# A change to a kernel

A Trainium2 kernel in raw Bass. Each change is traced through the code before it is run; then its result is given, and at the end why.

## The inputs

From the reference program:

~~~python
kernel_name = 'mk_recurrent_d1_jaxref_r4_062429'
_drawn_inputs = setup_inputs
def setup_inputs(seed: int=0):
    np.random.seed(seed)
    _w = jnp.asarray
    def _L0_attn_setup():
        import jax, jax.numpy as jnp
        import numpy as np
        DIM = 256
        NUM_HEADS = 16
        DIM_HEAD = DIM // NUM_HEADS
        NORM = DIM_HEAD ** (-0.5)
        key = jax.random.key(seed)
        k0, k1, k2, k3 = jax.random.split(key, 4)
        B, N = (2, 512)
        x = jax.random.normal(k0, (B, N, DIM), dtype=jnp.float32)
        Wq = jax.random.normal(k1, (NUM_HEADS, DIM_HEAD, DIM_HEAD), dtype=jnp.float32) * DIM_HEAD ** (-0.5)
        Wp = jax.random.normal(k2, (DIM, DIM), dtype=jnp.float32) * DIM ** (-0.5)
        bp = jax.random.normal(k3, (DIM,), dtype=jnp.float32) * 0.01
        return {'x': x, 'Wq': Wq, 'Wp': Wp, 'bp': bp}
    _L0_attn_in = _L0_attn_setup()
    def _L0_ffn_setup():
        import jax, jax.numpy as jnp
        import numpy as np
        import math
        BETA = 0.9
        THRESHOLD = 1.0
        NUM_STEPS = 5
        ALPHA = 2.0
        @jax.custom_vjp
        def spike_fn(u):
            return (u > 0).astype(u.dtype)
        def _spike_fwd(u):
            return (spike_fn(u), u)
        def _spike_bwd(u, g):
            s = jnp.pi / 2.0 * ALPHA * u
            return (g * (ALPHA / 2.0) / (1.0 + s * s),)
        spike_fn.defvjp(_spike_fwd, _spike_bwd)
        key = jax.random.key(seed)
        k1, k2, k3 = jax.random.split(key, 3)
        n_embd = 256
        x = jax.random.normal(k1, (4, 512, n_embd), dtype=jnp.float32)
        W_fc = jax.random.normal(k2, (4 * n_embd, n_embd), dtype=jnp.float32) / math.sqrt(n_embd)
        W_proj = jax.random.normal(k3, (n_embd, 4 * n_embd), dtype=jnp.float32) / math.sqrt(4 * n_embd)
        return {'x': x, 'W_fc': W_fc, 'W_proj': W_proj}
    _L0_ffn_in = _L0_ffn_setup()
    _d = {'L0_attn_x': _L0_attn_in['x'], 'L0_attn_Wq': _L0_attn_in['Wq'], 'L0_attn_Wp': _L0_attn_in['Wp'], 'L0_attn_bp': _L0_attn_in['bp'], 'L0_ffn_W_fc': _L0_ffn_in['W_fc'], 'L0_ffn_W_proj': _L0_ffn_in['W_proj']}
    _x0 = _d['L0_attn_x']
    _d['L0_attn_x'] = jax.random.normal(jax.random.fold_in(jax.random.key(seed), 1), (16, 1024, 256), dtype=_x0.dtype)
    del _x0
    return _d
def setup_inputs(seed=0):
    import zlib
    import numpy as np
    out = dict(_drawn_inputs(seed))
    spreads = {}
    factors = {'L0_attn_bp': 8.0}
    for name, (base, spread) in spreads.items():
        noise = np.random.default_rng([zlib.crc32(name.encode()), seed]).standard_normal(out[name].shape)
        drawn = base * np.exp(spread * noise) if base else spread * noise
        out[name] = jnp.asarray(drawn.astype(out[name].dtype))
    for name, factor in factors.items():
        out[name] = (out[name] * factor).astype(out[name].dtype)
    return out
~~~

## The kernel

This version passes the check below. Parts that the changes do not touch are left out, as marked.

~~~python
from contextlib import ExitStack
from concourse import mybir
FP32 = mybir.dt.float32
FP16 = mybir.dt.float16
BF16 = mybir.dt.bfloat16
INT32 = mybir.dt.int32
ALU = mybir.AluOpType
ACT = mybir.ActivationFunctionType
AX = mybir.AxisListType
B, N, D = 16, 1024, 256
H, DH = 16, 16
F = 4 * D
P = 128
TT = N // P
KD = D // P
KF = F // P
HALF = 512
NH = N // HALF
G = 4
NG = H // G
UNITS = NH * NG
STEPS = UNITS * TT
STRIP = P // G
ROUND = 2
LAG = 7
BLOCKS = {0: 3, 3: 4, 7: 3, 10: 3, 13: 3}
SHARE = [3, 4, 3, 3, 3]
TURNS = [(2 * TT * unit + at, length) for unit in range(UNITS) for at, length in BLOCKS.items()]
LAP = 2
AHEAD = 4
BASES = (0, 64)
ROWS = 64 + 49
LN_EPS = 1e-5
BETA, THRESHOLD, SPIKE_STEPS = 0.9, 1.0, 5
QS = 1024.0
SCORE_SCALE = 4.0 / (QS * QS)
TWO_CROW = 0x6C006C00
CROW = 4096.0
SHIFT = 15.5
R2MAX = 130.0
XS = 1024.0
WS = 4096.0
HS = 64.0
RS = 1024.0
WMAX = 15.0
W2MAX = 3.5
def spike_thresholds():
    import numpy as np
    def count(y):
        mem, spikes = np.float32(0), 0
        for _ in range(SPIKE_STEPS):
            reset = np.float32(mem - np.float32(THRESHOLD) > 0)
            mem = np.float32(np.float32(np.float32(BETA) * mem) + y) - reset * np.float32(THRESHOLD)
            spikes += int(mem - np.float32(THRESHOLD) > 0)
        return spikes
    found = []
    for k in range(1, SPIKE_STEPS + 1):
        low, high = 0, int(np.float32(64.0).view(np.int32))
        while high - low > 1:
            mid = (low + high) // 2
            low, high = (low, mid) if count(np.int32(mid).view(np.float32)) >= k else (mid, high)
        found.append(float(np.int32(high).view(np.float32)))
    return found
FC, Y, PROJ, XT, Q, C = "fc", "y", "proj", "xt", "q", "c"
COUNT = {FC: KF * NH, Y: TT // 2, PROJ: TT // 2, XT: KD * NH, Q: KD * NH, C: NH}
PREP = [(XT, k) for k in range(4)] + [(Q, k) for k in range(4)] + [(C, k) for k in range(2)]
TAIL = [(PROJ, k) for k in range(2, 4)]
BANK = {FC: [k % KF % 3 for k in range(16)], Y: [1, 2, 1, 2], PROJ: [2, 0, 2, 0], XT: [0, 0, 2, 0], Q: [0, 2, 2, 1], C: [1, 0]}
TERMS = ((0, 0), (0, 1), (1, 0))
PIECES = {FC: 6, Y: 48, PROJ: 12}
COLUMNS = {FC: 2, Y: 1, PROJ: 1}
PLAIN = [(XT, 2, 0, 0), (XT, 3, 1, 0), (Q, 0, 1, -1), (Q, 1, 3, 0), (Q, 2, 3, -1), (Q, 3, 5, 0), (C, 0, 5, -1), (C, 1, 7, 0)]
def prep_groups(exact):
    return [group for group in PREP if not (exact and group[0] == C)]
def prep_bank(n):
    return n % 3
def bank_of(kind, k, first):
    return (k + 2) % 3 if first and kind == FC and k < KF else BANK[kind][k]
def stretches(first, last):
    return (0, 4, 16, 29, 40) if first else (0, 9, 18, 27, 36) if last else (0, 9, 18, 31, 40)
def streams(first, last):
    early = [[(0, FC, k) for k in range(1, 8)] + [(-1, PROJ, 2), (-1, PROJ, 3)],
             [(0, FC, k) for k in range(8)] + [(-1, PROJ, 2)]]
    second = [[(0, Y, 0), (0, FC, 8), (0, Y, 1)], [(-1, PROJ, 3), (0, Y, 1), (0, Y, 0)]]
    if first:
        early = [[(0, FC, k) for k in range(AHEAD, KF)], [None] + [(0, FC, k) for k in range(AHEAD, KF - 1)]]
        second = [[(0, Y, 0), (0, FC, 8), (0, Y, 1)], [(0, FC, 7), (0, Y, 1), (0, Y, 0)]]
    return [(early, [12] * len(early[0])), (second, [60, 48]),
            ([[(0, FC, k) for k in range(9, 16)] + [(0, PROJ, 0), (0, PROJ, 1)], [(0, FC, k) for k in range(8, 16)] + [(0, PROJ, 0)]], [12] * 9),
            ([[(0, Y, 2), None if last else (1, FC, 0), (0, Y, 3)], [(0, PROJ, 1), (0, Y, 3), (0, Y, 2)]], [60, 48])]
def slot_starts(begin, end, lengths):
    share = [SHARE[i % len(BLOCKS)] for i in range(begin, end)]
    at, slot, starts = 0, begin, []
    for n, length in enumerate(lengths):
        upto = max(slot + 1, begin + round((at + length) / sum(lengths) * (end - begin)))
        own = share[slot - begin:upto - begin]
        starts += [(at + length * sum(own[:i]) / sum(own), slot + i) for i in range(upto - slot)]
        at, slot = at + length, upto
    return starts
def plan(first, last, exact):
    slots, ends = [[] for _ in TURNS], {}
    begins = stretches(first, last)
    for n, (pair, lengths) in enumerate(streams(first, last)):
        if not pair[0]:
            continue
        starts = slot_starts(begins[n], begins[n + 1], lengths)
        pieces = []
        for rows, groups in enumerate(pair):
            at = 0
            for group in groups:
                if group is None:
                    at += 12
                    continue
                kind = group[1]
                for i in range(PIECES[kind]):
                    pieces.append((at, rows, group, i))
                    at += COLUMNS[kind]
        opened = {pair[1][0]}
        for at, rows, group, i in sorted(pieces):
            kind = group[1]
            slot = [index for start, index in starts if start <= at + 1e-6][-1]
            own = [other for other in pieces if other[2] == group]
            later = group in opened or any(other[0] < at - COLUMNS[kind] * i for other in own if other[1] != rows)
            if exact:
                if i == PIECES[kind] - 1 and later:
                    slots[slot].append(group + (None, 0, True, True))
            else:
                slots[slot].append(group + (rows, i, not later, later))
            if i == PIECES[kind] - 1 and later:
                ends[group] = slot + 0.99
        if last:
            continue
        whole = []
        if n == 1:
            whole = [(XT, k, (6 if first else 10) + k) for k in range(2)]
        if n == 2:
            at = [[index for start, index in starts if 12 * half - 1e-6 <= start < 12 * half + 12 - 1e-6] for half in range(9)]
            whole = [(kind, k, at[half][which]) for kind, k, half, which in PLAIN]
        for kind, k, slot in whole:
            if not (exact and kind == C):
                slots[slot].append((1, kind, k, None, 0, True, True))
                ends[(1, kind, k)] = slot + 0.98
    if exact:
        for pieces in slots:
            pieces.sort(key=lambda piece: piece[2] if piece[1] == Y else 0)
    ahead = [(0, FC, k) for k in range(AHEAD)] if first else []
    for group in ahead:
        ends[group] = -1.0 + 0.1 * group[2]
    return ahead, slots, ends
def placed(first, last, at):
    usual, own = stretches(False, False), stretches(first, last)
    n = max(n for n in range(4) if usual[n] <= at)
    return own[n] + (at - usual[n]) * (own[n + 1] - own[n]) / (usual[n + 1] - usual[n])
class Signals:
    def __init__(self, sem, way):
        self.x_in = sem(f"{way}_x_in")
        self.x_again = sem(f"{way}_x_again")
        self.out_done = sem(f"{way}_out_done")
        self.q_out = sem(f"{way}_q_out")
        self.c_out = sem(f"{way}_c_out")
        self.scored = sem(f"{way}_scored")
        self.pv_done = sem(f"{way}_pv_done")
        self.exp_done = sem(f"{way}_exp_done")
        self.xhi_set = sem(f"{way}_xhi_set")
        self.xnt_set = sem(f"{way}_xnt_set")
        self.y_set = sem(f"{way}_y_set")
        self.th_set = sem(f"{way}_th_set")
        self.stat_set = sem(f"{way}_stat_set")
        self.aggr_set = sem(f"{way}_aggr_set")
        self.xn_set = sem(f"{way}_xn_set")
        self.relu_set = sem(f"{way}_relu_set")
        self.hhi_set = sem(f"{way}_hhi_set")
        self.fc_taken = self.hhi_set if way == "bounded" else self.relu_set
        self.qhi_set = sem(f"{way}_qhi_set")
        self.qlo_set = sem(f"{way}_qlo_set")
        self.c_set = sem(f"{way}_c_set")
        self.min_set = sem(f"{way}_min_set")
        self.cnt_link = sem(f"{way}_cnt_link")
        self.gate_set = sem(f"{way}_gate_set")
# ... lines 180 to 198 left out
        self.stack_in = [sem(f"{way}_stack_in{g}") for g in range(NG)]
        self.half_done = {kind: sem(f"{way}_half_{kind}") for kind in PIECES}
        self.pe_done = {kind: sem(f"{way}_pe_{kind}") for kind in COUNT}
def build(nc, x, wq_t, wq_e, wp_s, bp, wfc_t, wfc_rows, wproj_t, consts, q_scratch, c_scratch, q_own_scratch,
# ... lines 203 to 207 left out
    with ctx:
        def sb(name, shape, dtype):
            return ctx.enter_context(nc.sbuf_tensor(name, shape, dtype))
        def sem(name):
            return ctx.enter_context(nc.semaphore(name))
        w_fc = sb("w_fc", [P, KD, F], FP32)
        w_proj = sb("w_proj", [P, KF, D], FP32)
        w_p = sb("w_p", [P, NG // 2, D], FP32)
        w_q = sb("w_q", [P, KD, P], FP32)
# ... lines 217 to 238 left out
        NE = 4 * ROUND
# ... lines 240 to 245 left out
        r_squared = sb("r_squared", [P, HALF], FP32)
        h_t = sb("h_t", [P, KF, HALF], FP32)
        y_sb = sb("y_sb", [P, 2, HALF], FP32)
        def halves(tensor):
            flat = tensor[:, :, :].rearrange("p a b -> p (a b)").bitcast(FP16)
            return flat.rearrange("p (s a b) -> p s a b", s=2, a=tensor.shape[1])
# ... lines 252 to 267 left out
        scores = [ctx.enter_context(nc.psum_tensor(f"scores{i}", [P, 2, HALF], FP32)) for i in range(2)]
        acc = ctx.enter_context(nc.psum_tensor("acc", [P, HALF], FP32))
        aux = [ctx.enter_context(nc.psum_tensor(f"aux{i}", [P, HALF], FP32)) for i in range(3)]
# ... lines 271 to 287 left out
        def wait(eng, semaphore, value):
            if not (isinstance(value, int) and value <= 0):
                eng.wait_ge(semaphore, value)
        def wait_apart(eng, semaphore, value):
            wait(eng, semaphore, value)
            eng.nop(nofuse=True)
        def emptied(s, kind, b, k):
            return {FC: (s.fc_taken, b * 16 + (k + 1)), Y: (s.y_set, b * 4 + (k + 1)), PROJ: (s.s_set, b * 4 + (k + 1)),
                    XT: (s.xnt_set, b * 4 + (k + 1)), Q: (s.qlo_set, b * 4 + (k + 1)), C: (s.c_set, b * 2 + (k + 1))}[kind]
        def stack_parts(odd, at):
            parts, base = q_scratch.rearrange("(i w) s e n -> w s e i n", w=2)[odd], BASES[odd]
            return [(stack[base + row:base + row + DH, at, :], parts[part, :, at, :])
                    for stack, order in ((key_stack, (0, 0, 1)), (query_stack, (0, 1, 0))) for row, part in zip((0, 16, 33), order)]
        block = ctx.enter_context(nc.Block())
        def batches(eng, body):
            body(0, 0, True, False)
            with nc.Fori(1, B - LAP, LAP, engines=(eng.engine,), hint_back_edge=True) as b:
                for n in range(LAP):
                    body(b + n, (1 + n) % 2, False, False)
            body(B - 1, (B - 1) % 2, False, True)
        def in_general(eng, run):
            eng.wait_ge(bounded.out_done, B * 32 + 16)
            eng.wait_ge(flag_set, 1)
            beyond = eng.value_load(flag[0:1, 0:1], min_val=0, max_val=1)
            with eng.If(beyond > 0):
                run(general, True)
        @block.sync
        def _(sp):
# ... lines 316 to 328 left out
            def run(s, exact):
                stack_loads = 16 * (4 if exact else 14)
                def load_x(b):
                    wait_apart(sp, s.pe_done[XT], b * 4)
                    wait_apart(sp, s.vones_set, b * 4)
                    sp.dma_start(x_tok[:, :, :], x_v[b, :, :, :]).then_inc(s.x_in, 16)
# ... lines 335 to 367 left out
                def store_out(b, half):
                    sp.wait_ge(s.comb_set, b * 4 + (2 * half + 2))
                    sp.dma_start(out_v[b, :, 4 * half:4 * half + 4, :], x_out[:, :, :]).then_inc(s.out_done, 16)
                def load_again(b, half):
                    wait(sp, s.out_done, b * 32 + 16 * half)
                    sp.dma_start(x_out[:, :, :], x_v[b, :, 4 * half:4 * half + 4, :]).then_inc(s.x_again, 16)
                def place_max(b):
                    sp.wait_ge(s.max_set, b * 129 + 129)
                    sp.dma_start(max_scratch, row_max_t).then_inc(s.max_out, 16)
                    wait_apart(sp, s.max_out, b * 16 + 16)
                    wait(sp, s.scored, b * 128)
                    for half in range(NH):
                        for odd, base in enumerate(BASES):
                            sp.dma_start(q_rows[half][base + 32:base + 33, :, :],
                                         max_scratch.rearrange("(a i w s t) n -> w s a i (t n)", a=1, w=2, i=H // 2, s=NH)[odd, half]) \
                                .then_inc(s.max_in, 16)
                def load_checks():
                    sp.wait_ge(s.pe_done[XT], B * 4)
                    sp.wait_ge(s.vones_set, B * 4)
                    sp.dma_start(fc_rows[:, :, :], wfc_rows.rearrange("(k p) d -> p k d", p=P)).then_inc(checks_in, 16)
                    sp.dma_start(proj_again[:, :, :], wproj_t).then_inc(checks_in, 16)
                def collect_bound():
                    sp.wait_ge(used_set, 12)
                    sp.dma_start(bound_scratch, used_most[:, :]).then_inc(flag_out, 16)
                    sp.wait_ge(flag_out, 16)
                    sp.dma_start(used_all, bound_scratch.rearrange("p a -> a p")).then_inc(flag_in, 16)
# ... lines 394 to 434 left out
        def _(pe):
            def run(s, exact):
                def product(out, a, b, first=True, last=True):
                    for n, (x, y) in enumerate(TERMS):
                        ins = nc.tensor.matmul(out, a(x), b(y), start=first and n == 0, stop=last and n == 2)
                    return ins
                def half_piece(b, parity, kind, k, rows, i, begins, ends, bank):
                    here = slice(64 * rows, 64 * rows + 64)
                    x, y = TERMS[i % 3]
# ... lines 444 to 462 left out
                def tail_pair(k, pair):
                    for t in range(2):
                        col = (2 * k + t) % 4 * P
                        ins = product(aux[BANK[PROJ][k]][:, t * D:(t + 1) * D], lambda x: res16[:, x, 1, pair, col:col + P],
                                      lambda x: w_p16[:, x, pair, :], pair == 0 and t == 0, pair == 1 and t == 1)
                    return ins
                def half_ready(b, kind, k):
                    return s.half_done[kind], b * COUNT[kind] + (k + 1 - (AHEAD if kind == FC else 0))
# ... lines 471 to 555 left out
                def score(bank, head, half, j):
                    base, at = BASES[head % 2], head // 2
                    if not exact:
                        return nc.tensor.matmul(bank, key_stack[base:base + 49, at, j * P:(j + 1) * P],
                                                query_stack[base:base + 49, at, half * HALF:(half + 1) * HALF], start=True, stop=True)
                    nc.tensor.matmul(bank, q_rows[j // 4][base:base + DH, at, j % 4 * P:(j % 4 + 1) * P],
                                     q_rows[half][base:base + DH, at, :], start=True, stop=False)
                    return nc.tensor.matmul(bank, pick_max[base:base + 33, :], q_rows[half][base:base + 33, at, :], start=False, stop=True)
                def score_tile(b, tile):
                    unit, j = tile // (2 * TT), tile // 2 % TT
                    half, g = unit // NG, unit % NG
                    if tile % (2 * TT) == 0 and half == 0 and not exact:
                        pe.wait_ge(s.stack_in[g], b * 224 + 224)
                    wait(pe, s.exp_done, b * 128 + (tile - 1))
                    for n in range(2):
                        ins = score(scores[tile % 2][:, n, :], G * g + 2 * (tile % 2) + n, half, j)
                    ins.then_inc(s.scored, 1)
# ... lines 573 to 594 left out
                def body(b, parity, first, last):
# ... lines 596 to 603 left out
                    else:
                        holder = {0: (0, FC, 0), 1: (-1, Y, 2), 2: (-1, Y, 3)}
                    def bank_free(group):
                        offset, kind, k = group
                        bank = bank_of(kind, k, first and offset == 0)
                        before, of, which = holder[bank]
                        pe.wait_ge(*emptied(s, of, b + before, which))
                        holder[bank] = group
                        return aux[bank]
                    def side(piece):
# ... lines 614 to 624 left out
                        if ends and i == 0:
                            pe.wait_ge(*half_ready(b + offset, kind, k))
                        ins = half_piece(b + offset, (parity + offset) % 2, kind, k, rows, i, begins, ends, bank)
                        if ends and i == PIECES[kind] - 1:
# ... lines 629 to 660 left out
                for (kind, k), free in zip(TAIL, ((s.y_set, B * 4), (s.s_set, (B - 1) * 4 + 2))):
# ... lines 662 to 664 left out
                    else:
                        pe.wait_ge(s.res_set, B * 8)
                        tail_pair(k, 1).then_inc(s.pe_done[PROJ], 1)
            run(bounded, False)
            in_general(pe, run)
        @block.scalar
        def _(act):
            def run(s, exact):
                def x_hi(k, bank):
                    chunk, half = k % 2, k // 2
                    act.wait_ge(s.pe_done[XT], k + 1)
                    nc.scalar.activation(xn_t16[0][:, 0, chunk, half * HALF:(half + 1) * HALF], bank[:, :], ACT.Copy,
                                         scale=XS).then_inc(s.xhi_set, 1)
                def tanh(b, k):
                    act.wait_ge(s.cnt_link, b * 20 + (k + 1) * 5)
                    nc.scalar.activation(y_sb[:, k % 2, :], cnt[:, k, :], ACT.Tanh, scale=0.5 / SPIKE_STEPS).then_inc(s.th_set, 1)
                if not exact:
                    act.wait_ge(wq_in, H * 16)
# ... lines 683 to 692 left out
                def relu_ahead(k):
                    act.wait_ge(s.pe_done[FC], k + 1)
                    wait(act, s.h_set, k - 1)
                    nc.scalar.activation(r[:, k % 2, :], aux[bank_of(FC, k, True)][:, :], ACT.Relu, scale=HS ** 0.5 / (XS * WS)).then_inc(s.relu_set, 1)
                if not exact:
                    act.wait_ge(folded, 1)
# ... lines 699 to 726 left out
        def _(dve):
# ... lines 728 to 735 left out
            def run(s, exact):
                def ln_stats(b, t):
                    if t == 0:
                        dve.wait_ge(s.x_in, b * 16 + 16)
                        wait(dve, s.xn_set, b * 8)
                    nc.vector.bn_stats(stats[:, t, :], x_tok[:, t, :]).then_inc(s.stat_set, 1)
                    if t == TT - 1:
                        wait_apart(dve, s.rstd_set, b)
                        wait_apart(dve, s.stat_set, b * 8 + 8)
                        for u in range(TT):
                            nc.vector.bn_aggr(mean_var[:, u, :], stats[:, u, :]).then_inc(s.aggr_set, 1)
                def ln_apply(b, t):
                    dve.wait_ge(s.rstd_set, b + 1)
                    nc.vector.tensor_scalar(x_tok[:, t, :], x_tok[:, t, :], mean_var[:, t, 0:1], rstd[:, t:t + 1],
                                            ALU.subtract, ALU.mult).then_inc(s.xn_set, 1)
                def q_split(b, k, bank):
# ... lines 752 to 754 left out
                    if exact:
                        wait(dve, s.q_out, b * 32)
                        nc.vector.tensor_scalar(q_own[:, chunk, cols], bank[:, :], 1.0, None, ALU.mult).then_inc(s.qlo_set, 1)
                        return
                    wait(dve, s.q_out, b * 64)
                    wait(dve, s.sq_set, b * 4)
                    nc.vector.tensor_scalar(q_hi[:, chunk, cols], bank[:, :], QS / (XS * WS), None, ALU.mult).then_inc(s.qhi_set, 1)
                    dve.wait_ge(s.qhi_set, b * 4 + (k + 1))
                    nc.vector.scalar_tensor_tensor(q_lo[:, chunk, cols], bank[:, :], QS / (XS * WS), q_hi[:, chunk, cols],
                                                   ALU.mult, ALU.subtract).then_inc(s.qlo_set, 1)
                def c_rows(b, k, bank):
                    dve.wait_ge(s.pe_done[C], b * 2 + (k + 1))
                    wait(dve, s.c_out, b * 16)
                    wait(dve, s.min_set, b * 2)
                    nc.vector.tensor_scalar(c_row[:, k * HALF:(k + 1) * HALF], bank[0:H, :], -1.0 / CROW,
                                            -SHIFT * QS * QS / CROW, ALU.mult, ALU.add).then_inc(s.c_set, 1)
                    if k == NH - 1:
                        dve.wait_ge(s.c_set, b * 2 + 2)
                        nc.vector.tensor_reduce(c_min[:, 1:2], c_row[:, :], AX.X, ALU.min).then_inc(s.min_set, 1)
                        dve.wait_ge(s.min_set, b * 2 + 1)
                        nc.vector.tensor_tensor(c_min[:, 0:1], c_min[:, 0:1], c_min[:, 1:2], ALU.min).then_inc(s.min_set, 1)
                def x_split(b, parity, k, bank):
                    chunk, half = k % 2, k // 2
                    cols = slice(half * HALF, (half + 1) * HALF)
                    wait(dve, s.pe_done[FC], (b - 1) * 16)
                    dve.wait_ge(s.pe_done[XT], b * 4 + (k + 1))
                    if exact:
                        nc.vector.tensor_scalar(xn_t[parity][:, chunk, cols], bank[:, :], 1.0, None, ALU.mult).then_inc(s.xnt_set, 1)
                        return
                    nc.vector.tensor_scalar(xn_t16[parity][:, 0, chunk, cols], bank[:, :], XS, None, ALU.mult).then_inc(s.xhi_set, 1)
                    x_lo(b, parity, k, bank)
                def x_lo(b, parity, k, bank):
                    chunk, half = k % 2, k // 2
                    cols = slice(half * HALF, (half + 1) * HALF)
                    dve.wait_ge(s.xhi_set, b * 4 + (k + 1))
                    nc.vector.scalar_tensor_tensor(xn_t16[parity][:, 1, chunk, cols], bank[:, :], XS, xn_t16[parity][:, 0, chunk, cols],
                                                   ALU.mult, ALU.subtract).then_inc(s.xnt_set, 1)
                def y_out(b, k, bank):
                    wait(dve, s.gate_set, b * 4 + (k - 1))
                    dve.wait_ge(s.pe_done[Y], b * 4 + (2 * (k // 2) + 2))
                    nc.vector.tensor_scalar(y_sb[:, k % 2, :], bank[:, :], 1.0 if exact else 1.0 / (HS * WS), None, ALU.mult) \
                        .then_inc(s.y_set, 1)
                def split_lo(w16, stage, split):
                    dve.wait_ge(split, 1)
                    nc.vector.scalar_tensor_tensor(w16[:, 1, :, :], stage, WS, w16[:, 0, :, :],
                                                   ALU.mult, ALU.subtract).then_inc(split, 1)
                    dve.wait_ge(split, 2)
                def split_fold():
                    split_lo(w_p16, fold_bank, wp_split)
                    nc.vector.tensor_reduce(fold_range[:, 0:1], fold_bank, AX.XY, ALU.max).then_inc(used_set, 1)
                    nc.vector.tensor_reduce(fold_range[:, 1:2], fold_bank, AX.XY, ALU.min).then_inc(wp_split, 1)
                def relu(b, k, bank, ahead):
                    if not ahead:
                        dve.wait_ge(s.pe_done[FC], b * 16 + (k + 1))
                        wait(dve, s.h_set, b * 16 + (k - 1))
                        nc.vector.tensor_scalar(r[:, k % 2, :], bank[:, :], 0.0, 1.0 if exact else HS ** 0.5 / (XS * WS),
                                                ALU.max, ALU.mult).then_inc(s.relu_set, 1)
                    if exact:
                        return
                    wait(dve, s.pe_done[Y], b * 4 + (2 * (k // KF)))
                    dve.wait_ge(s.relu_set, b * 16 + (k + 1))
                    nc.vector.scalar_tensor_tensor(h_t16[:, 0, k % KF, :], bank[:, :], HS ** 0.5 / (XS * WS), r[:, k % 2, :],
                                                   ALU.mult, ALU.mult).then_inc(s.hhi_set, 1)
                def spikes(b, k, levels):
                    if levels[0] == 0:
                        dve.wait_ge(s.y_set, b * 4 + (k + 1))
                    link = b * 20 + k * 5
                    for n in levels:
                        if n == 0:
                            nc.vector.tensor_scalar(cnt[:, k, :], y_sb[:, k % 2, :], thresholds[0], None, ALU.is_ge).then_inc(s.cnt_link, 1)
                            continue
                        dve.wait_ge(s.cnt_link, link + n)
                        nc.vector.scalar_tensor_tensor(cnt[:, k, :], y_sb[:, k % 2, :], thresholds[n], cnt[:, k, :],
                                                       ALU.is_ge, ALU.add).then_inc(s.cnt_link, 1)
                def gate(b, k):
                    dve.wait_ge(s.th_set, b * 4 + (k + 1))
                    nc.vector.scalar_tensor_tensor(cnt[:, k, :], y_sb[:, k % 2, :], 1.0, cnt[:, k, :], ALU.add, ALU.mult).then_inc(s.gate_set, 1)
                def take_sums(b, unit):
                    wait(dve, s.scaled_set, b * 8 + unit)
                    if unit % 2 == 0:
                        wait(dve, s.res_set, b * 8 + unit)
                    dve.wait_ge(s.pv_done, b * 128 + (unit + 1) * 2 * TT)
                    nc.vector.transpose(acc_t[:, :, :].rearrange("p c r -> p (c r)"), acc[:, :]).then_inc(s.acct_set, 1)
                def normalise(b, unit):
                    own, sums = (slice(DH, STRIP), 0) if unit % 2 else (slice(0, DH), DH)
                    dve.wait_ge(s.acct_set, b * 8 + (unit + 1))
                    nc.vector.reciprocal(recip[:, :, :], acc_t[:, :, sums:sums + 1]).then_inc(s.recip_set, 1)
                    dve.wait_ge(s.recip_set, b * 8 + (unit + 1))
                    nc.vector.tensor_tensor(scaled_t[:, :, own], acc_t[:, :, own],
                                            recip[:, :, :].broadcast_to((P, HALF // STRIP, DH)), ALU.mult).then_inc(s.scaled_set, 1)
                def split_sums(b, pair):
                    wait(dve, s.pe_done[PROJ], (b - 1) * 4 + (2 * (pair // 2) + 2))
                    dve.wait_ge(s.scaled_set, b * 8 + (2 * pair + 2))
                    if exact:
                        nc.vector.transpose(res[:, pair // 2, pair % 2, :],
                                            scaled_t[:, :, :].rearrange("p c r -> p (c r)")).then_inc(s.res_set, 2)
                        return
                    nc.vector.tensor_scalar(scaled_t16[:, 0, :, :], scaled_t[:, :, :], RS, None, ALU.mult).then_inc(s.split_set, 1)
                    dve.wait_ge(s.split_set, b * 8 + (2 * pair + 1))
                    nc.vector.scalar_tensor_tensor(scaled_t16[:, 1, :, :], scaled_t[:, :, :], RS, scaled_t16[:, 0, :, :],
                                                   ALU.mult, ALU.subtract).then_inc(s.split_set, 1)
                def turn_sums(b, pair):
                    if exact:
                        return
                    dve.wait_ge(s.split_set, b * 8 + (2 * pair + 2))
                    for x in range(2):
                        nc.vector.transpose(res16[:, x, pair // 2, pair % 2, :],
                                            scaled_t16[:, x, :, :].rearrange("p c r -> p (c r)")).then_inc(s.res_set, 1)
                def add_bias(b, k, bank):
                    dve.wait_ge(s.pe_done[PROJ], b * 4 + (k + 1))
                    wait(dve, s.comb_set, b * 4 + k)
                    for t in range(2):
                        here = slice(t * D, (t + 1) * D)
                        if exact:
                            ins = nc.vector.tensor_tensor(s_b[:, here], bank[:, here], b_p[:, :], ALU.add)
                        else:
                            ins = nc.vector.scalar_tensor_tensor(s_b[:, here], bank[:, here], 1.0 / (RS * WS), b_p[:, :], ALU.mult, ALU.add)
                    ins.then_inc(s.s_set, 1)
                def combine(b, k):
                    dve.wait_ge(s.s_set, b * 4 + (k + 1))
                    dve.wait_ge(s.gate_set, b * 4 + (k + 1))
                    nc.vector.scalar_tensor_tensor(s_b[:, :], s_b[:, :], 0.5 / SPIKE_STEPS, cnt[:, k, :],
                                                   ALU.mult, ALU.mult).then_inc(s.comb_link, 1)
                    dve.wait_ge(s.comb_link, b * 4 + (k + 1))
                    dve.wait_ge(s.x_again, b * 32 + 16 * (k // 2 + 1))
                    tiles = slice(2 * (k % 2), 2 * (k % 2) + 2)
                    nc.vector.tensor_tensor(x_out[:, tiles, :], s_b[:, :].rearrange("p (t d) -> p t d", t=2),
                                            x_out[:, tiles, :], ALU.add).then_inc(s.comb_set, 1)
                def row_maxima(b):
                    wait(dve, s.max_t, b)
                    for i in range(H * TT):
                        dve.wait_ge(s.max_scored, b * 128 + (i + 1))
                        nc.vector.tensor_reduce(row_max[:, i // TT, i % TT:i % TT + 1],
                                                scores[i % 2][:, :, :].rearrange("p a n -> p (a n)"), AX.X, ALU.max) \
                            .then_inc(s.max_set, 1)
                    dve.wait_ge(s.max_t, b + 1)
                    wait(dve, s.max_out, b * 16)
                    nc.vector.tensor_scalar(row_max_t, scores[0][:, 0, 0:P], -1.0, None, ALU.mult).then_inc(s.max_set, 1)
                def reduce_bounds():
                    dve.wait_ge(squared, 3)
# ... lines 895 to 901 left out
                    dve.wait_ge(used_set, 7)
                    nc.vector.tensor_scalar(used[:, 0:1], used[:, 0:1], 1.0 / W2MAX, None, ALU.mult).then_inc(used_set, 1)
                    nc.vector.tensor_scalar(used[:, 1:3], used[:, 1:3], 1.0 / (WMAX * WMAX), None, ALU.mult).then_inc(used_set, 1)
                    nc.vector.tensor_scalar(used[:, 3:4], used[:, 3:4], 1.0 / WMAX, None, ALU.mult).then_inc(used_set, 1)
                    dve.wait_ge(s.min_set, B * 2)
                    nc.vector.tensor_scalar(used[0:H, 4:5], c_min[:, 0:1], -CROW / (QS * QS * (R2MAX + SHIFT)), None, ALU.mult) \
                        .then_inc(used_set, 1)
                    dve.wait_ge(used_set, 11)
                    nc.vector.tensor_reduce(used_most[:, :], used[:, :], AX.X, ALU.max).then_inc(used_set, 1)
                def set_flag():
                    dve.wait_ge(flag_in, 16)
                    nc.vector.tensor_reduce(used_all[:, 0:1], used_all, AX.X, ALU.max).then_inc(flag_part, 1)
                    dve.wait_ge(flag_part, 1)
                    nc.vector.tensor_scalar(flag[:, :], used_all[:, 0:1], 1.0, None, ALU.is_gt).then_inc(flag_set, 1)
                if exact:
                    for base in BASES:
# ... lines 918 to 927 left out
                if not exact:
                    dve.wait_ge(wq_split, 1)
                    nc.vector.scalar_tensor_tensor(w_q16[:, 1, :, :], w_q[:, :, :], WS, w_q16[:, 0, :, :],
                                                   ALU.mult, ALU.subtract).then_inc(wq_split, 1)
                for n, (kind, k) in enumerate(prep_groups(exact)):
                    bank = aux[prep_bank(n)]
                    if kind == XT and exact:
                        x_split(0, 0, k, bank)
                    if kind == XT and not exact:
                        x_lo(0, 0, k, bank)
                    if kind == Q:
# ... lines 939 to 944 left out
                def body(b, parity, first, last):
                    _, _, ends = plan(first, last, exact)
                    if exact:
                        row_maxima(b)
                    tasks = []
                    def usual(at):
                        return placed(first, last, at)
                    for (offset, kind, k), at in ends.items():
                        bank = aux[bank_of(kind, k, first and offset == 0)]
                        if kind == FC:
                            tasks.append((at, relu, (b, k, bank, first and not exact and k < 2)))
                        if kind == Y and (last or k < 2):
                            tasks.append((at + 0.001 * k, y_out, (b, k, bank)))
                        if kind == PROJ:
                            tasks.append((usual(32.05) if offset == 0 and k == 1 else at + 0.005, add_bias, (b + offset, k, bank)))
                        if kind == XT:
                            tasks.append((at, x_split, (b + 1, 1 - parity, k, bank)))
                        if kind == Q:
                            tasks.append((at, q_split, (b + 1, k, bank)))
                        if kind == C:
                            tasks.append((at, c_rows, (b + 1, k, bank)))
                    if not first:
                        for k in range(2, 4):
                            tasks.append((0.001 * k, y_out, (b - 1, k, aux[BANK[Y][k]])))
                        tasks += [(usual(at), task, args) for at, task, args in (
                            (0.3, spikes, (b - 1, 2, (0, 1))), (3.3, spikes, (b - 1, 2, (2, 3, 4))), (5.6, gate, (b - 1, 2)),
                            (13.3, spikes, (b - 1, 3, (0, 1))), (14.3, spikes, (b - 1, 3, (2, 3, 4))), (17.2, gate, (b - 1, 3)),
                            (9.6, combine, (b - 1, 2)), (17.3, combine, (b - 1, 3)))]
                    tasks += [(usual(at), task, args) for at, task, args in (
                        (27.5, spikes, (b, 0, (0, 1))), (28.3, spikes, (b, 0, (2, 3, 4))), (31.7, gate, (b, 0)),
                        (32.3, spikes, (b, 1, (0, 1))), (33.3, spikes, (b, 1, (2, 3, 4))), (36.7, gate, (b, 1)),
                        (31.8, combine, (b, 0)), (36.8, combine, (b, 1)))]
                    if last:
                        for k in range(2, 4):
                            tasks.append((36.6 + (k - 2), spikes, (b, k, range(SPIKE_STEPS))))
                    if not last:
                        (stats_at, stats_by), (apply_at, apply_by) = ((0.6, 0.3), (3.0, 0.3)) if first else ((4.0, 0.5), (8.6, 0.4))
                        for t in range(TT):
                            tasks.append((stats_at + stats_by * t, ln_stats, (b + 1, t)))
                            tasks.append((apply_at + apply_by * t, ln_apply, (b + 1, t)))
                    elif not exact:
                        tasks.append((usual(17.0), reduce_bounds, ()))
                        tasks.append((usual(24.0), set_flag, ()))
                    if first and not exact:
                        tasks.append((-0.85, split_fold, ()))
                        tasks.append((-0.65, split_lo, (w_proj16, proj_stage, proj_split)))
                    for unit in range(-1, UNITS - 1):
                        of, which = (b, unit) if unit >= 0 else (b - 1, UNITS - 1)
                        at = len(BLOCKS) * (unit + 1) + 1.4
                        if unit >= 0 or not first:
                            tasks.append((at, take_sums, (of, which)))
                            tasks.append((at + 0.01, normalise, (of, which)))
                            if which % 2:
                                wait_for = {-1: 1.1, 1: 0.8, 3: 3.9 if not last else 1.0, 5: 2.3}[unit]
                                tasks.append((at + wait_for, split_sums, (of, which // 2)))
                                tasks.append((at + wait_for + 0.01, turn_sums, (of, which // 2)))
                    for _, task, args in sorted(tasks, key=lambda task: task[0]):
                        task(*args)
                batches(dve, body)
                for k in range(2, 4):
                    gate(B - 1, k)
                take_sums(B - 1, UNITS - 1)
                normalise(B - 1, UNITS - 1)
                split_sums(B - 1, UNITS // 2 - 1)
                turn_sums(B - 1, UNITS // 2 - 1)
                for kind, k in TAIL:
                    add_bias(B - 1, k, aux[BANK[kind][k]])
                    combine(B - 1, k)
            run(bounded, False)
            in_general(dve, run)
        @block.gpsimd
        def _(pool):
# ... lines 1017 to 1020 left out
            def run(s, exact):
                def inv_std(b):
                    wait(pool, s.xn_set, b * 8)
                    wait_apart(pool, s.aggr_set, b * 8 + 8)
                    nc.gpsimd.tensor_scalar(var_eps[:, :], mean_var[:, :, 1], LN_EPS, None, ALU.add).then_inc(s.veps_set, 1)
                    pool.wait_ge(s.veps_set, b + 1)
                    nc.gpsimd.tensor_tensor(rstd[:, :], var_eps[:, :], minus_half[:, :], ALU.pow).then_inc(s.rstd_set, 1)
                def square_q(b, k):
                    chunk, half = k % 2, k // 2
                    cols = slice(half * HALF, (half + 1) * HALF)
                    pool.wait_ge(s.qhi_set, b * 4 + (k + 1))
                    wait(pool, s.pe_done[C], b * 2)
                    nc.gpsimd.tensor_tensor(q_sq[:, chunk, cols], q_hi[:, chunk, cols], q_hi[:, chunk, cols], ALU.mult).then_inc(s.sq_set, 1)
                def place_v(b, g):
                    wait(pool, s.pv_done, (b - 1) * 128 + (NG + g + 1) * 2 * TT)
                    wait_apart(pool, s.xn_set, b * 8 + 8)
                    at = 16 * (g % 2)
                    nc.gpsimd.tensor_copy(v_ones[:, :, G * g:G * g + G, at:at + DH],
                                          x_tok[:, :, G * g * DH:(G * g + G) * DH].rearrange("p t (h e) -> p t h e", h=G)).then_inc(s.vones_set, 1)
                def square_h(b, k):
                    f = k % KF
                    pool.wait_ge(s.relu_set, b * 16 + (k + 1))
                    wait(pool, s.pe_done[Y], b * 4 + (2 * (k // KF)))
                    tile = r[:, k % 2, :]
                    if exact:
# ... lines 1046 to 1052 left out
                def square_weights():
                    pool.wait_ge(checks_in, 2 * 16)
                    pool.wait_ge(s.q_out, B * 64)
                    pool.wait_ge(s.sq_set, B * 4)
                    for squares, w in ((fc_rows[:, :, :], fc_rows[:, :, :]), (proj_again[:, :, :], proj_again[:, :, :]),
                                       (wq_squares, w_q[:, :, :].rearrange("p k f -> p (k f)"))):
                        nc.gpsimd.tensor_tensor(squares, w, w, ALU.mult).then_inc(squared, 1)
# ... lines 1060 to 1066 left out
                def body(b, parity, first, last):
                    _, _, ends = plan(first, last, exact)
                    tasks = []
                    for (offset, kind, k), at in ends.items():
                        if kind == FC:
                            tasks.append((at, square_h, (b, k)))
                        if kind == Q and not exact:
                            tasks.append((at, square_q, (b + 1, k)))
                    if not last:
                        tasks.append((2.8 if first else 8.6, inv_std, (b + 1,)))
                        tasks += [(len(BLOCKS) * (NG + g + 1) + 1.4, place_v, (b + 1, g)) for g in range(NG)]
                    elif not exact:
                        tasks.append((placed(first, last, 11.0), square_weights, ()))
                    for _, task, args in sorted(tasks, key=lambda task: task[0]):
                        task(*args)
# ... lines 1082 to 1084 left out
def kernel(L0_attn_x, L0_attn_Wq, L0_attn_Wp, L0_attn_bp, L0_ffn_W_fc, L0_ffn_W_proj):
# ... lines 1086 to 1105 left out
    args = {k: nc.dram_tensor(k, v.shape, FP32, kind="ExternalInput").ap() for k, v in arrays.items()}
    q_scratch = nc.dram_tensor("q_scratch", (H, 2, DH, N), FP16, kind="Internal").ap()
    c_scratch = nc.dram_tensor("c_scratch", (H, N), FP16, kind="Internal").ap()
    q_own_scratch = nc.dram_tensor("q_own_scratch", (H, DH, N), FP32, kind="Internal").ap()
    max_scratch = nc.dram_tensor("max_scratch", (P, P), FP32, kind="Internal").ap()
    bound_scratch = nc.dram_tensor("bound_scratch", (P, 1), FP32, kind="Internal").ap()
    out = nc.dram_tensor("out", (B, N, D), FP32, kind="ExternalOutput").ap()
# ... lines 1113 to 1117 left out
~~~

## The check

Each version is built for the chip and then run in the instruction-level simulator with its race detector on. The run must end, and the outputs must be finite and agree with the reference within bounds. A version can fail by a data race, a semaphore race, a deadlock, NaN or inf, wrong values, a read of memory that it has not written, or a refusal by the build. The simulator fills memory that was never written with NaN and refuses most reads of bytes that still belong to an earlier tile.

## Change 1, to the kernel above

~~~diff
--- before.py
+++ after.py
@@ -24,7 +24,7 @@
 ROUND = 2
 LAG = 7
 BLOCKS = {0: 3, 3: 4, 7: 3, 10: 3, 13: 3}
-SHARE = [3, 4, 3, 3, 3]
+SHARE = [2, 3, 2, 2, 2]
 TURNS = [(2 * TT * unit + at, length) for unit in range(UNITS) for at, length in BLOCKS.items()]
 LAP = 2
 AHEAD = 4
@@ -69,7 +69,7 @@
 TERMS = ((0, 0), (0, 1), (1, 0))
 PIECES = {FC: 6, Y: 48, PROJ: 12}
 COLUMNS = {FC: 2, Y: 1, PROJ: 1}
-PLAIN = [(XT, 2, 0, 0), (XT, 3, 1, 0), (Q, 0, 1, -1), (Q, 1, 3, 0), (Q, 2, 3, -1), (Q, 3, 5, 0), (C, 0, 5, -1), (C, 1, 7, 0)]
+PLAIN = [(XT, 2, 0, True), (XT, 3, 2, False), (Q, 0, 3, True), (Q, 1, 5, False), (Q, 2, 6, True), (Q, 3, 8, False), (C, 0, 9, True), (C, 1, 11, False)]
 def prep_groups(exact):
     return [group for group in PREP if not (exact and group[0] == C)]
 def prep_bank(n):
@@ -77,7 +77,7 @@
 def bank_of(kind, k, first):
     return (k + 2) % 3 if first and kind == FC and k < KF else BANK[kind][k]
 def stretches(first, last):
-    return (0, 4, 16, 29, 40) if first else (0, 9, 18, 27, 36) if last else (0, 9, 18, 31, 40)
+    return (0, 4, 16, 29, 40) if first else (0, 9, 19, 28, 38) if last else (0, 9, 18, 31, 40)
 def streams(first, last):
     early = [[(0, FC, k) for k in range(1, 8)] + [(-1, PROJ, 2), (-1, PROJ, 3)],
              [(0, FC, k) for k in range(8)] + [(-1, PROJ, 2)]]
@@ -85,8 +85,8 @@
     if first:
         early = [[(0, FC, k) for k in range(AHEAD, KF)], [None] + [(0, FC, k) for k in range(AHEAD, KF - 1)]]
         second = [[(0, Y, 0), (0, FC, 8), (0, Y, 1)], [(0, FC, 7), (0, Y, 1), (0, Y, 0)]]
-    return [(early, [12] * len(early[0])), (second, [60, 48]),
-            ([[(0, FC, k) for k in range(9, 16)] + [(0, PROJ, 0), (0, PROJ, 1)], [(0, FC, k) for k in range(8, 16)] + [(0, PROJ, 0)]], [12] * 9),
+    return [(early, [12 * len(early[0])]), (second, [60, 48]),
+            ([[(0, FC, k) for k in range(9, 16)] + [(0, PROJ, 0), (0, PROJ, 1)], [(0, FC, k) for k in range(8, 16)] + [(0, PROJ, 0)]], [24] * 4 + [12]),
             ([[(0, Y, 2), None if last else (1, FC, 0), (0, Y, 3)], [(0, PROJ, 1), (0, Y, 3), (0, Y, 2)]], [60, 48])]
 def slot_starts(begin, end, lengths):
     share = [SHARE[i % len(BLOCKS)] for i in range(begin, end)]
@@ -126,23 +126,23 @@
                     slots[slot].append(group + (None, 0, True, True))
             else:
                 slots[slot].append(group + (rows, i, not later, later))
-            if i == PIECES[kind] - 1 and later:
-                ends[group] = slot + 0.99
         if last:
             continue
         whole = []
         if n == 1:
-            whole = [(XT, k, (6 if first else 10) + k) for k in range(2)]
+            whole = [(XT, k, (6 if first else 10) + k, True) for k in range(2)]
         if n == 2:
-            at = [[index for start, index in starts if 12 * half - 1e-6 <= start < 12 * half + 12 - 1e-6] for half in range(9)]
-            whole = [(kind, k, at[half][which]) for kind, k, half, which in PLAIN]
-        for kind, k, slot in whole:
+            whole = [(kind, k, begins[n] + turn, behind) for kind, k, turn, behind in PLAIN]
+        for kind, k, slot, behind in whole:
             if not (exact and kind == C):
-                slots[slot].append((1, kind, k, None, 0, True, True))
-                ends[(1, kind, k)] = slot + 0.98
+                slots[slot].insert(len(slots[slot]) if behind else 0, (1, kind, k, None, 0, True, True))
     if exact:
         for pieces in slots:
             pieces.sort(key=lambda piece: piece[2] if piece[1] == Y else 0)
+    for turn, pieces in enumerate(slots):
+        for n, (offset, kind, k, rows, i, _, closing) in enumerate(pieces):
+            if closing and (rows is None or i == PIECES[kind] - 1):
+                ends[(offset, kind, k)] = turn + 0.3 + 0.69 * (n + 1) / len(pieces)
     ahead = [(0, FC, k) for k in range(AHEAD)] if first else []
     for group in ahead:
         ends[group] = -1.0 + 0.1 * group[2]
@@ -976,7 +976,7 @@
                         (31.8, combine, (b, 0)), (36.8, combine, (b, 1)))]
                     if last:
                         for k in range(2, 4):
-                            tasks.append((36.6 + (k - 2), spikes, (b, k, range(SPIKE_STEPS))))
+                            tasks.append((38.6 + (k - 2), spikes, (b, k, range(SPIKE_STEPS))))
                     if not last:
                         (stats_at, stats_by), (apply_at, apply_by) = ((0.6, 0.3), (3.0, 0.3)) if first else ((4.0, 0.5), (8.6, 0.4))
                         for t in range(TT):
~~~

### Trace

1. The hunks in order.
   - `SHARE` goes from [3,4,3,3,3] to [2,3,2,2,2]. It weights the slot boundaries in `slot_starts`.
   - `PLAIN` gets turn offsets and a `behind` flag in place of half numbers. It places XT 2-3, Q 0-3 and C 0-1 (next batch) in the third stretch. `BANK` is unchanged.
   - `stretches` for the last batch goes to (0, 9, 19, 28, 38).
   - `streams`: the early lengths merge into one run, and the third stretch becomes `[24] * 4 + [12]`.
   - `plan`: whole groups are inserted at the front or the end of a slot, and `ends` is recomputed from the position in the slot.
   - Last-batch `spikes` for k = 2, 3 move from 36.6/37.6 to 38.6/39.6 on the Vector queue.
   No buffer, shape or semaphore is added.

2. `SHARE` itself. `share[slot - begin:upto - begin]` is used only as a ratio, `sum(own[:i]) / sum(own)`. It moves columns among slots and nothing else.

3. Third stretch, first batch (`begins[2]` = 16, `begins[3]` = 29, total 108 columns). The values of `upto` come from round(24/108*13) = round(2.89) = 3, round(5.78) = 6, round(8.67) = 9, round(11.56) = 12 and 13. So slots 16-18 cover columns 0-24, 19-21 cover 24-48, 22-24 cover 48-72, 25-27 cover 72-96, and 28 covers 96-108. Inside 19-21 the shares by i % 5 are 2, 2, 3, which gives starts 24, 30.9 and 37.7.

4. Which banks do the streamed groups hold? Rows 0 run FC 9, 10, 11, ... and rows 1 run FC 8, 9, 10, ..., 12 columns per group. FC k, for k from 9, opens at column 12(k-9) and closes at the end of the following 12 columns. With `BANK[FC]` = k % 8 % 3, the banks of FC 8 to 15 are 0,1,2,0,1,2,0,1, and PROJ 0 and 1 have banks 2 and 0. The free bank by half is: h0 2, h1 0, h2 1, h3 2, h4 0, h5 1, h6 2, h7 0.

5. XT 2: turn 0, slot 16, behind. The slot holds columns below 10.3, which is half 0. `BANK[XT][2]` = 2, the free bank, so this one fits.

6. XT 3: turn 2, slot 18, in front. Slot 18 starts at 17.1, so its first piece is at 18, inside half 1. Bank 0 is needed. Its last user FC 8 closed at the end of half 0, in slot 17, so the Vector engine can empty it.

7. Q 0: turn 3, slot 19, behind. Does a streamed group already hold bank 0 there? Slot 19 contains columns 24 to 30. At column 24 the rows-0 stream starts FC 11, bank 11 % 8 % 3 = 0. Its i = 0 piece is in the slot list when `slots[slot].insert(len(slots[slot]), ...)` puts Q 0 after it. `BANK[Q][0]` is also 0. The helper `bank_of` shifts only FC with k < 8, so FC 11 is not moved in the first batch.

8. What does the Tensor queue do at Q 0? `bank_free` is printed: it takes `before, of, which = holder[bank]` and does `pe.wait_ge(*emptied(s, of, b + before, which))`. FC 11's beginning piece, placed earlier in the same slot, has left `holder[0]` at (0, FC, 11). `emptied` for that is `s.fc_taken` at b*16 + 12, which in the bounded way is `hhi_set` ≥ 12. Increment 12 of `hhi_set` comes from `relu(b, 11, ...)`, which first does `dve.wait_ge(s.pe_done[FC], b * 16 + (k + 1))`, that is ≥ 12. That value comes only with the closing rows-1 piece of FC 11, at columns 36 to 46. Those columns lie in slots 20 and 21 and are later in the same Tensor program. So the Tensor queue waits for the Vector engine, and the Vector engine waits for a matmul behind that wait.

9. The code of `side` and of the whole-group helper between `bank_free` and the matmul is partly left out. Could Q 0 use another bank? The Vector side fixes it: `bank = aux[bank_of(kind, k, first and offset == 0)]` gives aux[0] to `q_split`. The Tensor engine must therefore write aux[0] while FC 11 is half summed. If no wait were met, a start=True matmul there would clear and overwrite the sum, so correctness is lost either way; with the printed `bank_free` it is a stop.

10. Did the base avoid this? With nine lengths of 12, the base put half 1 in slots 17-18 and half 2 in slot 19, and Q 0 sat at the end of slot 18. FC 11 had not opened by then, and bank 0 was held by XT 3, already complete. The change moves Q 0 by one slot across the opening of FC 11.

11. A middle batch, `begins[2]` = 18. The slots 21-23 have shares 3, 2, 2, with starts 24, 34.3 and 41.1. Slot 21 holds columns 24 to 34, and Q 0 follows FC 11's rows-0 pieces. The same cycle forms.

12. The other whole groups.
   - Q 1, slot 23 in front, is in half 3 with bank 2 free.
   - Q 2, slot 24 behind, columns 48 to 54, is in half 4. It wants bank 2 while FC 13 (bank 2) is open; only 0 is free. Second cycle.
   - Q 3, slot 26 in front, is in half 5 with bank 1 free.
   - C 0, slot 27 behind, is in half 6. It wants bank 1 while FC 15 (bank 1) is open. Third cycle.
   - C 1, slot 29 in front, is in half 7 with bank 0 free.
   The three `True` entries from turn 3 on all need a bank table that rotates differently from the printed one.

13. The early stretch is one run of 12 × its group count. It changes only rounding of starts, and its streamed bank order does not change. XT 0 and XT 1 are still appended, both bank 0, in slots 6 and 7 (first), under stretch 2, where FC 8 is bank 0 in the rows-0 stream. Stretch 2 spans slots 4-15, with 60 columns in slots 4 to round(12*60/108) = 7, that is slots 4-10. FC 8 starts at column 48 and slot 7 ends well before it, so these fit.

14. The last-batch moves (`stretches` and spikes at 38.6) affect batch 15 only, far after the stop. `y_out` for k = 2, 3 has `ends` below 38, so the spikes still follow it.

15. Weighing. The cycle at Q 0 of batch 0 depends on no timing: a Tensor wait precedes in program order the matmul that its satisfaction needs. It arises in the bounded way, which always runs first. No earlier access race appeared in the printed lines. The forecast is a deadlock in the first batch's third stretch, with `hhi_set` never reaching 12.

Verdict before the run: it deadlocks (chance of passing: 4 in 100).

### Result

The version failed with a data race.

~~~text
PsumBankConflict: PSUM bank conflict (core 0): PE WRITE(aux1) and the earlier DVE READ(aux1) both use PSUM bank 6, partitions 0-31, and nothing orders them: the earlier instruction is DVE instruction #107 and engine PE is only synchronized with DVE instructions through #106.
Prior Instruction I-20396 : DVE TensorScalarPtr wait:S[bounded_pe_y]>=2 out=[dt.float32@y_sb_set:[[1024, 128], [1, 512]]] in=[dt.float32@aux1_set:[[512, 128], [1, 512]], 0.000003814697265625] op0=AluOpType.mult reverse0=False op1=AluOpType.bypass reverse1=False apply_transpose=False is_tensor_scalar_addr=False is_scalar_tensor_tensor=False is_tensor_tensor_scan=False negate_second_output=False  update:S[bounded_y_set]++1
Current Instruction I-1668 :  PE Matmult wait:S[bounded_y_set]>=1 out=[dt.float32@aux1_set:[[512, 128], [1, 512]]] in=[dt.float16@xn_t0_set+512:[[4096, 64], [1, 512]], dt.float16@w_fc_set+128:[[4096, 64], [1, 128]]] start_tensor_calc=True stop_tensor_calc=False tile_size=(64, 128) tile_position=(0, 0) 
  Fil
~~~

## Trying a fix

DVE #107, scaled by 1/(HS*WS), is `y_out` for Y 0: it reads aux1 and is not ordered before the PE write. That write's own wait is `bounded_y_set` >= 1; its offsets 512 and 128 fit FC 9. The text is cut at "Fil". Y 1 and Y 0 close at column 107, rows 0 sorted first. The new `ends[...] = turn + 0.3 + ...` therefore puts Y 1 earlier by more than `0.001 * k`. `y_out` for k = 1 runs first and supplies count 1. A repair can restore k order; the task key does so, also for Y 2 and Y 3 in the last batch. Behind it waits the cycle of steps 7, 8, 11 and 12: `BANK` must give Q 0, Q 2 and C 0 the free banks 1, 0 and 2.

~~~diff
--- before.py
+++ after.py
@@ -66,5 +66,5 @@
 PREP = [(XT, k) for k in range(4)] + [(Q, k) for k in range(4)] + [(C, k) for k in range(2)]
 TAIL = [(PROJ, k) for k in range(2, 4)]
-BANK = {FC: [k % KF % 3 for k in range(16)], Y: [1, 2, 1, 2], PROJ: [2, 0, 2, 0], XT: [0, 0, 2, 0], Q: [0, 2, 2, 1], C: [1, 0]}
+BANK = {FC: [k % KF % 3 for k in range(16)], Y: [1, 2, 1, 2], PROJ: [2, 0, 2, 0], XT: [0, 0, 2, 0], Q: [1, 2, 0, 1], C: [2, 0]}
 TERMS = ((0, 0), (0, 1), (1, 0))
 PIECES = {FC: 6, Y: 48, PROJ: 12}
@@ -955,5 +955,5 @@
                             tasks.append((at, relu, (b, k, bank, first and not exact and k < 2)))
                         if kind == Y and (last or k < 2):
-                            tasks.append((at + 0.001 * k, y_out, (b, k, bank)))
+                            tasks.append((int(at) + 0.99 + 0.001 * k, y_out, (b, k, bank)))
                         if kind == PROJ:
                             tasks.append((usual(32.05) if offset == 0 and k == 1 else at + 0.005, add_bias, (b + offset, k, bank)))
~~~

Both Y groups close in one slot, so the new key runs Y 0 before Y 1 and each `y_set` count names its bank. Q 0 takes bank 1 between FC 9 and FC 12, Q 2 bank 0 between FC 11 and FC 14, C 0 bank 2 between FC 13 and PROJ 0, in first and middle batches alike. No count or space grows. The remaining risk is a second order of tasks or a left-out helper that the shifted slots upset. Chance of passing: 77 in 100.

The patched version passed the check.

The pass means that the check found no race, deadlock or wrong value in the patched version; it was not run on a chip. It cures the fault: `y_set` again counts Y groups by k. The `BANK` hunk was not tested alone, and no run showed the cycle it mends, which rests in part on left-out lines of `side`. For `y_out` alone the position formula is given up, which moves Y 1's task to just behind Y 0's. No other printed key shows this swap.

## Why change 1 failed

The deciding rule is in the code: `emptied` lets a counting semaphore name a buffer, which holds only while the increments keep their order. Before the change both Y groups had slot + 0.99, and `at + 0.001 * k` kept Y 0 first. A chip is exposed to harm: Y 0 can be overwritten unread, and the Trainium skill says a TensorE write overlapping a VectorE read in one bank and quadrant raises `PSUM_COLLISION` and mostly returns wrong data.

The trace in hindsight. Step 1 noted that `ends` is "recomputed from the position in the slot", but no step ran that formula for Y. Step 14 checked only that the last batch's spikes follow `y_out`, and step 15's "No earlier access race appeared" is false, because it took the Vector order as unchanged. In the first batch slot 15 starts at column 99.3 and holds 16 pieces, so Y 1 gets 15.947 + 0.001 and Y 0 gets 15.99: the swap shows there, ahead of Q 0 in slot 19.

The cycle of steps 7 to 12 was not reached, since the detector stopped at FC 9. The recount supports it: the banks free in halves 2, 4 and 6 are 1, 0 and 2, while the failing table gives Q 0, Q 2 and C 0 banks 0, 2 and 1. The patched version's `Q: [1, 2, 0, 1], C: [2, 0]` matches the free banks.

Step 6 errs on a slot: FC 8's last piece is at column 10, below 10.29, so it closes in slot 16, not 17. Its conclusion survives. Step 13 errs in saying that the merged early run changes only rounding of starts: the `SHARE` weights now apply across it, so the first batch's early slots start at columns 0, 10.7, 26.7 and 37.3 in place of 0, 12, 24 and 36. The order of the streamed groups is unchanged.

To carry over. When a change alters the sort keys that order a consumer's tasks, recompute the keys of the groups that share a counter, above all those closing in the same slot, and check that each shared counter still reaches its value k + 1 through group k, since the producer takes a PSUM bank as free by that count.
